# A change to a kernel

A Trainium2 kernel in raw Bass. Each change is traced through the code before it is run; then its result is given, and at the end why.

## The inputs

From the reference program:

~~~python
kernel_name = 'mk_conv_seq_d2_conv_nchw96_r2_b770cd'
~~~

The reference program's inputs, by name, type and shape:

~~~text
x: float32 [4, 48, 128, 128]
L0_conv_norm1_g: float32 [48]
L0_conv_norm1_b: float32 [48]
L0_conv_qkv_w: float32 [144, 48]
L0_conv_qkv_b: float32 [144]
L0_conv_rpb_table: float32 [225, 4]
L0_conv_proj_w: float32 [48, 48]
L0_conv_proj_b: float32 [48]
L0_conv_norm2_g: float32 [48]
L0_conv_norm2_b: float32 [48]
L0_conv_fc1_w: float32 [192, 48]
L0_conv_fc1_b: float32 [192]
L0_conv_fc2_w: float32 [48, 192]
L0_conv_fc2_b: float32 [48]
L0_conv_rel_idx: int32 [64, 64]
L1_conv_w1: float32 [288, 48]
L1_conv_g1: float32 [288]
L1_conv_b1: float32 [288]
L1_conv_m1: float32 [288]
L1_conv_v1: float32 [288]
L1_conv_wd: float32 [288, 1, 3, 3]
L1_conv_gd: float32 [288]
L1_conv_bd: float32 [288]
L1_conv_md: float32 [288]
L1_conv_vd: float32 [288]
L1_conv_w2: float32 [48, 288]
L1_conv_g2: float32 [48]
L1_conv_b2: float32 [48]
L1_conv_m2: float32 [48]
L1_conv_v2: float32 [48]
~~~

## The kernel

This version passes the check below. Parts that the changes do not touch are left out, as marked.

~~~python
from contextlib import ExitStack
import numpy as np
import concourse.bass as bass
from concourse import mybir
F32 = mybir.dt.float32
I32 = mybir.dt.int32
ALU = mybir.AluOpType
ACT = mybir.ActivationFunctionType
AX_X = mybir.AxisListType.X
P = 128
B, C, H, W = 4, 48, 128, 128
WS, NH = 8, 4
HD = C // NH
NT = WS * WS
EPS = 1e-5
ONE = 64
GW = 64
PAIRS = GW // (2 * WS)
TOK = PAIRS * 2 * NT
GROUPS = B * (H // WS) * (W // GW)
VE = HD + 1
MID = 112
HID0 = 4 * C
HID1 = 288
PH, PW = 8, 8
PIN, POUT = (PH + 2) * (PW + 2), PH * PW
PC, PR = 8, 16
PATCHES = PC * PR
MROWS = 112
HALF = PC * PW
SC = HALF + 2
CH = 96
# ... lines 33 to 39 stand in the diff
DUNIT = 16
DEPTHS = CH // DUNIT
def wait(eng, sem, n):
    if not isinstance(n, int) or n >= 1:
        eng.wait_ge(sem, n)
def bc(ap, axis, n):
    a = ap.unsqueeze(axis)
# ... lines 47 to 186 stand in the diff
        sem = lambda n: ctx.enter_context(nc.semaphore(n))
        ident = sb("ident", [P, P])
        eps = sb("eps", [P, 1])
        w_qk, w_v, w_o = sb("w_qk", [P, 112]), sb("w_v", [P, 2 * C]), sb("w_o", [P, 2 * C])
# ... lines 191 to 197 stand in the diff
        cen, cen2 = ([sb(f"{n}{s}", [P, PAIRS, C]) for s in range(2)] for n in ("cen", "cenb"))
        sq = sb("sq", [P, 2 * PAIRS, C])
        xn = [sb(f"xn{s}", [P, PAIRS, ONE]) for s in range(2)]
# ... lines 201 to 203 left out
        kb = [sb(f"kb{s}", [P, 2 * PAIRS, NH, NT]) for s in range(2)]
# ... lines 205 to 209 left out
        on = sb("on", [P, PAIRS, ONE])
        oT = sb("oT", [P, TOK // 2])
        mid = [sb(f"mid{s}", [P, PAIRS, MID]) for s in range(2)]
        psum = ctx.enter_context(nc.psum_tensor("psum1", [P, 8, 512], F32))
        ps_s = psum[:, 0:2, :]
        ps_p = psum[:, 2:4, :]
        ps_k = psum[:, 4:6, 0:TOK // 2]
        ps_a, ps_b = psum[:, 6, :], psum[:, 7, :]
        ps_xT, ps_v, ps_y = ps_a[:, 0:TOK // 2], ps_a[:, 0:PAIRS * C], ps_a[:, TOK // 2:TOK // 2 + PAIRS * C]
# ... lines 219 to 225 stand in the diff
            sem(n) for n in ("sum_done", "cen_done", "sq_done", "sqs_done", "ln_done", "rstd_done", "xn_done"))
        xnT_ready, xnT_copied, qk_ready, q_copied, k_copied = (
            sem(n) for n in ("xnT_ready", "xnT_copied", "qk_ready", "q_copied", "k_copied"))
        v_ready, v_copied, s_ready, top_done, sub_done, exp_done = (
            sem(n) for n in ("v_ready", "v_copied", "s_ready", "top_done", "sub_done", "exp_done"))
        pT_ready, pT_copied, o_ready, rden_done, on_done, oT_ready, oT_copied, y_ready, res_done = (
            sem(n) for n in ("pT_ready", "pT_copied", "o_ready", "rden_done", "on_done", "oT_ready", "oT_copied",
# ... lines 233 to 246 stand in the diff
            return 16 * NH // 2 * (i - s) + 16 * NH
        def halves(t):
            return t.rearrange("q (a e t) -> q e a t", e=2, t=P)
        W_FIXED, FIXED = 3, 23
        def has(g):
            return not isinstance(g, int) or 0 <= g < GROUPS
        def schedule(eng, step):
            for i in range(-4, 6):
                step(i, i % 2)
            with eng.Fori(6, GROUPS - 7, 2) as i:
                step(i, 0)
                step(i + 1, 1)
# ... lines 259 to 264 stand in the diff
            LOADED_INTO = len(constants)
            constants += [(t[...], 0.0) for t in (qa[0], qa[1], qk_row, vb[0], vb[1], kb[0], kb[1], mid[0], mid[1],
                                                  xn[0], xn[1], on, sq)]
            constants += [(t[:, :, C:C + 1], 1.0) for t in (xn[0], xn[1], on)]
            constants += [(vb[s][NT * h:NT * h + NT, :, :, :, VE * h + HD], 1.0) for s in range(2) for h in range(2)]
            for n, (t, value) in enumerate(constants):
                nc.gpsimd.memset(t, value).then_inc(fixed, 1)
                pool.wait_ge(fixed, n + 1)
            assert (LOADED_INTO, len(constants)) == (W_FIXED, FIXED)
        @block.scalar
        def _(act):
            act.wait_ge(fixed, W_FIXED)
            for dst, src in ((ident[:, :], d["ident"]), (qkv_w[0:C, :], d["qkv_wT"]), (qkv_w[ONE:ONE + C, :], d["qkv_wT"]),
                             (qkv_b[:, :], d["qkv_b"]), (ln_g[0:C, :], d["n1_g"]), (ln_g[ONE:ONE + C, :], d["n1_g"]),
                             (ln_b[:, :], d["n1_b"]),
# ... lines 280 to 292 stand in the diff
            dve.wait_ge(fixed, W_FIXED + 3)
            dve.wait_ge(w_loaded, 16 * W_LOADS)
            for s in range(2):
                last = nc.vector.tensor_copy(qa[s][0:NT, :].rearrange("q (n t) -> q n t", n=2 * PAIRS),
                                             bc(ident[0:NT, 0:NT], 1, 2 * PAIRS))
            last.then_inc(ident_put, 1)
            for e in range(2):
                r = slice(ONE * e, ONE * e + C)
                nc.vector.tensor_scalar(w_qk[r, 0:C], qkv_w[r, 0:C], ln_g[r, 0:1], HD ** -0.5, ALU.mult, ALU.mult)\
                    .then_inc(w_ready, 1)
                nc.vector.tensor_scalar(w_qk[r, ONE:ONE + C], qkv_w[r, C:2 * C], ln_g[r, 0:1], None, ALU.mult)\
                    .then_inc(w_ready, 1)
                nc.vector.tensor_scalar(w_v[r, C * e:C * e + C], qkv_w[r, 2 * C:3 * C], ln_g[r, 0:1], None, ALU.mult)\
                    .then_inc(w_ready, 1)
            dve.wait_ge(w_bias, 1)
            nc.vector.tensor_tensor(lnrow[:, :], ps_a[0:1, 0:3 * C], qkv_b[:, :], ALU.add).then_inc(lnrow_put, 1)
# ... lines 309 to 326 stand in the diff
                    sp.dma_start(d["tok_mid"][i - 3], mid[1 - s][:, :, :]).then_inc(stored[1 - s], 16)
                if has(i + 2):
                    sp.wait_ge(k_copied, i + 3)
                    for h in range(NH):
# ... lines 331 to 336 stand in the diff
        @block.tensor
        def _(pe):
            pe.wait_ge(w_ready, 6)
# ... lines 340 to 346 stand in the diff
                        at = 256 * (p % 2) + P * h
                        mm = nc.tensor.transpose(ps_p[:, k, at:at + P], prob[1 - s][:, NH * p + 2 * h:NH * p + 2 * h + 2, :],
                                                 ident[:, :])
                mm.then_inc(pT_ready, 1)
            def step(i, s):
                if has(i):
# ... lines 353 to 355 left out
                    for n in range(2 * PAIRS):
                        p, w = divmod(n, 2)
                        mm = nc.tensor.matmul(ps_s[NT * w:NT * w + NT, p // 2, 256 * (p % 2):256 * (p % 2) + 256],
                                              qa[s][:, NT * n:NT * n + NT], kb[s][:, n, :, :], start=True, stop=True)
                    mm.then_inc(s_ready, 1)
# ... lines 361 to 396 left out
                if has(i - 1):
                    pe.wait_ge(pT_copied, 2 * i)
                    pe.wait_ge(v_copied, i)
                    for p in range(PAIRS):
                        for h in range(2):
                            for w in range(2):
                                at = 2 * VE * (2 * p + h)
                                mm = nc.tensor.matmul(ps_o[NT * w:NT * w + NT, at:at + 2 * VE], probT[:, p, h, NT * w:NT * w + NT],
                                                      vb[1 - s][:, p, h, w, :], start=True, stop=True)
                    mm.then_inc(o_ready, 1)
                if has(i + 1):
                    wait(pe, res_done, i - 1)
                    for a in range(PAIRS // 2):
                        mm = nc.tensor.matmul(ps_v[:, 2 * C * a:2 * C * a + 2 * C], xnT[1 - s][:, P * a:P * a + P], w_v[:, :],
                                              start=True, stop=True)
                    mm.then_inc(v_ready, 1)
            schedule(pe, step)
        @block.vector
        def _(dve):
            def step(i, s):
                if has(i - 2):
                    dve.wait_ge(o_ready, i - 1)
# ... lines 419 to 426 stand in the diff
                    nc.vector.tensor_tensor(on[:, :, 0:C].rearrange("q p (h e) -> q p h e", h=NH), o[:, :, :, 0:HD],
                                            bc(rden[:, :].rearrange("q (p h) -> q p h", h=NH), 3, HD), ALU.mult)\
# ... lines 429 to 440 left out
                if has(i + 4):
                    dve.wait_ge(sum_done, i + 5)
                    nc.vector.scalar_tensor_tensor(cen[s][:, :, :], bc(sums[s][:, :], 2, C), -1.0 / C, x_of(i + 4),
                                                   ALU.mult, ALU.add).then_inc(cen_done, 1)
# ... lines 445 to 513 left out
        def _(pool):
            def step(i, s):
                if has(i - 3):
                    pool.wait_ge(cen2_done, i - 2)
                    pool.wait_ge(sqs_done, i + 3)
                    nc.gpsimd.tensor_tensor(sq[:, PAIRS:2 * PAIRS, :], cen2[1 - s][:, :, :], cen2[1 - s][:, :, :], ALU.mult)\
                        .then_inc(sq2_done, 1)
                if has(i + 3):
                    pool.wait_ge(rstd_done, i + 4)
                    wait(pool, xnT_ready, i + 2)
                    nc.gpsimd.tensor_tensor(xn[1 - s][:, :, 0:C], cen[1 - s][:, :, :], bc(rstd[:, 0:PAIRS], 2, C), ALU.mult)\
                        .then_inc(xn_done, 1)
                if has(i - 3):
                    pool.wait_ge(rstd_done, i + 4)
                    nc.gpsimd.tensor_tensor(mid[1 - s][:, :, 0:C], cen2[1 - s][:, :, :], bc(rstd[:, PAIRS:2 * PAIRS], 2, C), ALU.mult)\
                        .then_inc(mid_done, 1)
                if has(i + 4):
                    pool.wait_ge(cen_done, i + 5)
                    wait(pool, sqs_done, i + 4)
                    nc.gpsimd.tensor_tensor(sq[:, 0:PAIRS, :], cen[s][:, :, :], cen[s][:, :, :], ALU.mult).then_inc(sq_done, 1)
            schedule(pool, step)
def mlp(nc, d, block, room, psum, stored, emptied):
    REST = HID0 - P
    with ExitStack() as ctx:
        used = [0]
        def sb(name, shape):
            size = int(np.prod(shape[1:]))
            at, used[0] = used[0], used[0] + size
            t = room[0:shape[0], at:at + size]
            if len(shape) == 2:
                return t
            axes = "abc"[:len(shape) - 1]
            return t.rearrange(f"q ({' '.join(axes)}) -> q {' '.join(axes)}", **dict(zip(axes, shape[1:])))
        sem = lambda n: ctx.enter_context(nc.semaphore(n))
        ident = sb("ident2", [P, P])
        fc1, bias_row = sb("fc1", [C, HID0]), sb("bias_row", [1, HID0])
        g, b = sb("g2", [C, 1]), sb("b2", [C, 1])
        w1 = sb("w1", [P, HID0])
        w2 = sb("w2", [P, NT])
# ... lines 553 to 562 left out
        fixed, w_loaded, w_bias, w_ready = sem("m_fixed"), sem("m_loaded"), sem("m_bias"), sem("m_ready")
        loaded = [sem(f"mid_loaded{s}") for s in range(2)]
# ... lines 565 to 567 left out
        def has(j):
            return not isinstance(j, int) or 0 <= j < STRIPS
# ... lines 570 to 578 left out
        def _(sp):
            for s in range(2):
                sp.dma_start(mid[s][:, :, :, :].rearrange("q k p e -> q k (p e)"), d["mid_strips"][s])\
                    .then_inc(loaded[s], 16)
            sp.wait_ge(fixed, 1)
            for dst, src in ((ident[:, :], d["ident"]), (fc1[:, :], d["fc1_wT"]), (g[:, :], d["n2_g"]), (b[:, :], d["n2_b"]),
                             (w2[:, 0:C], d["fc2_wT"][0:P, :]), (w2r[0][0:REST, 0:C], d["fc2_wT"][P:HID0, :]),
                             (w2r[1][REST:P, 0:C], d["fc2_wT"][P:HID0, :]), (b1[:, :], d["fc1_b"][0:P, :]),
                             (b1r[0:REST, :], d["fc1_b"][P:HID0, :]), (b1r[REST:P, :], d["fc1_b"][P:HID0, :]),
                             (b2c[0:C, :], d["fc2_b"]), (b2c[ONE:ONE + C, :], d["fc2_b"])):
                sp.dma_start(dst, src).then_inc(w_loaded, 16)
            def load(j, s):
                if has(j):
                    wait(sp, turned, j - 1)
                    sp.dma_start(mid[s][:, :, :, :].rearrange("q k p e -> q k (p e)"),
                                 d["mid_strips"][j]).then_inc(loaded[s], 16)
            def step(j, s):
                load(j + 3, 1 - s)
                if has(j - 1):
                    sp.wait_ge(y_done, j)
                    for k in range(2):
                        x0 = (GW + 1) * k
                        sp.dma_start(d["img_strips"][:, j - 1, :, x0:x0 + GW + 1], y[1 - s][64 * k:64 * k + C, :, k:k + GW + 1])\
                            .then_inc(stored[1 - s], 16)
            schedule(sp, step)
# ... lines 604 to 671 left out
        def _(act):
            act.wait_ge(w_ready, 3)
            def step(j, s):
                if has(j + 1):
                    act.wait_ge(turned, j + 2)
                    nc.scalar.activation(lnT[1 - s][0:C, :, :].rearrange("q k t -> q (k t)"),
                                         ps_t[0:C, :, :].rearrange("q k t -> q (k t)"), ACT.Copy).then_inc(ln_copied, 1)
                if has(j):
                    for k in range(3):
                        act.wait_ge(hid_ready, 3 * j + k + 1)
                        nc.scalar.activation(hid[s][:, k, :], ps_h[:, k, :], ACT.Gelu,
                                             bias=(b1r if k == 2 else b1)[:, 0:1]).then_inc(gelu_done, 1)
            schedule(act, step)
def conv(nc, d):
    with ExitStack() as ctx:
        sb = lambda n, s: ctx.enter_context(nc.sbuf_tensor(n, s, F32))
        sem = lambda n: ctx.enter_context(nc.semaphore(n))
        ident = sb("ident3", [P, P])
        eps = sb("eps3", [P, 1])
        w1 = sb("ew", [P, CHUNKS, CH])
# ... lines 692 to 697 stand in the diff
        PART = 4
        piece = [sb(f"piece{s}", [P, PH + 2, SIDE]) for s in range(SLOTS)]
        xp = [sb(f"xp{s}", [P, PATCHES // 2, PIN]) for s in range(2)]
        h1 = sb("h1", [P, CH, PATCHES])
# ... lines 702 to 705 left out
        mats = [sb(f"mats{s}", [P, TCH, POUT]) for s in range(LOADS)]
        h2T = [sb(f"h2T{s}", [P, 2, PART * POUT]) for s in range(2)]
        y = sb("yc", [P, PR * PH, PC // 2 * PW])
        psum = ctx.enter_context(nc.psum_tensor("psum2", [P, 8, 512], F32))
        ring = [psum[:, s, :] for s in range(4)]
        ps_t = psum[:, 4:6, :]
        ps_y = [psum[:, 6 + s, :] for s in range(2)]
# ... lines 713 to 718 stand in the diff
        img_stored = [sem(f"img_stored{s}") for s in range(2)]
        mlp_gelu, mlp_done = sem("gelu_done"), sem("m_y_done")
        STEPS = [(pc, a, PART) for pc in range(PC // 2) for a in range(0, PR, PART)]
# ... lines 722 to 731 left out
        LEAD = 3
        assert EXPANDS == 2 * NSTEP
        def units_at(n):
            at = 2 * (n + LEAD - 1)
# ... lines 736 to 738 left out
        FIXED = 2 + 5 + 2 + SLOTS + 2 + LOADS + 2 + 2 * SLOTS
# ... lines 740 to 755 left out
        def ready_before_depthwise(k):
            return ready_before_expand(k) + EXPANDS
# ... lines 758 to 770 left out
        block = ctx.enter_context(nc.Block(name="mlp_conv"))
        def cut_piece(hx, j):
            slot, _ = place_of(j)
            src = piece[slot][:, :, :]
            src = bass.AP(src.tensor, src.offset, [list(src.ap[0]), [PW, PC // 2], [SIDE, PH + 2], [1, PW + 2]])
            dst = xp[hx][:, :, :].rearrange("k (c j) (r x) -> k j c r x", j=PR, x=PW + 2)[:, j]
            nc.gpsimd.tensor_copy(dst, src).then_inc(cut, 1)
        def close_borders(pool, hx, h):
            def ones(r):
                at = ONE * r + 32
# ... lines 781 to 786 left out
            last.then_inc(border_set, 1)
            pool.wait_ge(border_set, 2 * h + 1)
            for r in range(2):
# ... lines 790 to 795 stand in the diff
        @block.gpsimd
        def _(pool):
            constants = [(t[...], 0.0) for t in (w1, w2, *c2.values(), *h2T, *piece, *xp)]
# ... lines 799 to 802 left out
            for n, (t, value) in enumerate(constants):
                nc.gpsimd.memset(t, value).then_inc(fixed, 1)
                pool.wait_ge(fixed, n + 1)
            loads = [(ident[:, :], d["ident"]), (w1[0:C, :, :], d["w1T"]), (w1[ONE:ONE + C, :, :], d["w1T"])]
            loads += [(e[n], d[f"bn1_{n}"].partition_broadcast(P)) for n in "gbmv"]
# ... lines 808 to 816 stand in the diff
            pool.wait_ge(y_stored, 32)
            for s in range(2):
                pool.wait_ge(img_stored[s], 32 * (H // WS // 2))
            for j in range(PR):
# ... lines 821 to 824 left out
                    pool.dma_start(piece[slot][ONE * r:ONE * r + C, off:off + hi - lo, :],
                                   d["img_images"][:, 0, lo:hi, HALF // 2 * r:HALF // 2 * r + SIDE]).then_inc(first_loaded, 16)
# ... lines 827 to 834 stand in the diff
                    if j:
                        pool.wait_ge(cut, PR * h + j)
                    else:
                        pool.wait_ge(border_set, 2 * h)
                    cut_piece(h % 2, j)
                close_borders(pool, h % 2, h)
        mlp(nc, d, block, room, psum, img_stored, (mlp_gelu, mlp_done))
# ... lines 842 to 849 stand in the diff
                for j in range(PR):
                    slot, nth = place_of(j)
# ... lines 852 to 857 left out
            def chunk(b, hx, c, last):
                k = number(b, hx, c)
# ... lines 860 to 866 stand in the diff
                if c == CHUNKS - 1:
                    sp.wait_ge(y_done, NSTEP * (k + 1) + 1)
# ... lines 869 to 872 left out
            sp.wait_ge(y_stored, 32 * HALVES + 32)
        @block.tensor
        def _(pe):
            pe.wait_ge(w_ready, 5)
# ... lines 877 to 884 left out
            def expand(k, c, hx, j, copies=None):
                for u in range(2):
                    bank_free(k, j + u)
                for p in range(4):
                    if p == 3 and copies is not None:
                        pe.wait_ge(copied, copies)
                    for u in range(2):
                        rows = slice(ONE * u, ONE * u + ONE)
                        mm = nc.tensor.matmul(ring[(j + u) % 4][0:PIN, p:4 * CH:4], xp[hx][rows, 2 * j + p, :],
                                              w1[rows, c, :], start=True, stop=True)
                        if p == 3:
                            mm.then_inc(unit_ready, 1)
# ... lines 897 to 903 stand in the diff
                        if d == 1 and n == 4:
                            pe.wait_ge(y_done, NSTEP * k + 1)
                        for u in range(2):
                            ch = DUNIT * d + DUNIT // 2 * u + n
                            bank = psum[POUT * u:POUT * u + POUT, 4 * (d % 2) + u + 2 * (n // 4), :]
                            mm = nc.tensor.matmul(bank[:, n % 4:4 * PATCHES:4], mats[ch // TCH][:, ch % TCH, :], h1[:, ch, :],
                                                  start=True, stop=True)
                            if n == DUNIT // 2 - 1:
                                mm.then_inc(unit_ready, 1)
            def first():
                pe.wait_ge(mlp_gelu, 3 * STRIPS)
                pe.wait_ge(mlp_done, STRIPS)
                pe.wait_ge(border_set, 2)
                for j in range(0, EXPANDS, 2):
                    expand(0, 0, 0, j)
            def chunk(b, hx, c, last):
# ... lines 920 to 924 left out
                for n in range(NSTEP + 2):
# ... lines 926 to 931 left out
                    elif n == 1:
                        pe.wait_ge(copied, NSTEP * k + 1)
                    if n >= 2:
                        pe.wait_ge(copied, NSTEP * k + n - 1)
                        if n >= 4:
                            pe.wait_ge(y_done, NSTEP * k + n - 2)
                        for r in range(2):
                            if r == 1:
                                pe.wait_ge(copied, NSTEP * k + min(n, NSTEP))
                            mm = nc.tensor.matmul(ps_y[n % 2][64 * r:64 * r + 64, 0:POUT * STEPS[n - 2][2]], w2[:, c, :],
                                                  h2T[n % 2][:, r, :], start=True, stop=True)
                        mm.then_inc(y_ready, 1)
                    if n < NSTEP:
                        pc, a, m = STEPS[n]
                        for p in range(m):
                            for r in range(2):
                                rows = slice(POUT * r, POUT * r + POUT)
                                mm = nc.tensor.transpose(ps_t[0:CH, r, POUT * p:POUT * p + POUT], h2[rows, PR * pc + a + p, :],
                                                         ident[rows, rows])
                        mm.then_inc(turned, 1)
# ... lines 952 to 961 stand in the diff
                    evacuate_expand(j).then_inc(unit_act, 1)
            def filtered(k):
                for d in range(DEPTHS):
                    act.wait_ge(unit_ready, ready_before_depthwise(k) + 2 * d + 1)
                    for r in range(2):
                        evacuate_depthwise(d, 0, r).then_inc(unit_act, 1)
            def chunk(b, hx, c, last):
                k = number(b, hx, c)
                filtered(k)
                for n in range(NSTEP):
                    if not last:
                        expanded(k + 1, units_at(n))
                    act.wait_ge(turned, NSTEP * k + n + 1)
                    nc.scalar.activation(h2T[n % 2][0:CH, :, :],
                                         ps_t[0:CH, :, 0:POUT * PART], ACT.Copy).then_inc(copied, 1)
            def first():
                expanded(0, range(0, EXPANDS, 2))
                for s in range(2):
                    act.wait_ge(img_stored[s], 32 * (STRIPS // 2))
# ... lines 981 to 1002 stand in the diff
            for at, row in zip((32, ONE + 32), BIAS):
                lanes = slice(at, at + 32)
                last = nc.vector.scalar_tensor_tensor(
                    w1[lanes, :, :], e["b"][lanes, :, :], ident[lanes, row:row + 1], w1[lanes, :, :], ALU.mult, ALU.add)
            last.then_inc(w_ready, 1)
            def expanded(k, which):
                for j in which:
                    dve.wait_ge(unit_ready, ready_before_expand(k) + j + 2)
                    evacuate_expand(j + 1).then_inc(unit_dve, 1)
            def filtered(k):
                for d in range(DEPTHS):
                    dve.wait_ge(unit_ready, ready_before_depthwise(k) + 2 * d + 2)
                    for r in range(2):
                        evacuate_depthwise(d, 1, r).then_inc(unit_dve, 1)
            def add(n, b, hx, c, k):
# ... lines 1018 to 1036 left out
                else:
                    nc.vector.tensor_tensor(dst, src, dst, ALU.add).then_inc(y_done, 1)
# ... lines 1039 to 1051 left out
def block_program(nc, d):
    d["mid_strips"] = d["tok_mid"].rearrange("(j k) q e -> j q k e", k=2)
    d["tok_mid"] = d["tok_mid"].rearrange("g q (p e) -> g q p e", e=MID)
    d["img_strips"] = d["img_mid"].rearrange("c (j r) x -> c j r x", r=WS)
# ... lines 1056 to 1069 stand in the diff
    L0 = lambda n: np.asarray(inputs["L0_conv_" + n])
    L1 = lambda n: np.asarray(inputs["L1_conv_" + n])
    x = np.asarray(inputs["x"])
    groups = x.reshape(B, C, H // WS, WS, W // GW, GW // WS, WS).transpose(0, 2, 4, 1, 5, 3, 6)
    arrays = {
# ... lines 1075 to 1087 stand in the diff
        for n in "gbmv":
            arrays[f"{bn}_{n}"] = L1(n + k)
    for n in ("gd", "bd", "md", "vd"):
        arrays[n] = L1(n)
    arrays = {f"in_{n}": np.ascontiguousarray(a) for n, a in arrays.items()}
# ... lines 1093 to 1100 stand in the diff
    got = run_bass_kernel_spmd(nc, [arrays], core_ids=[0]).results[0]["out"]
    return got.reshape(halves).transpose(0, 3, 4, 1, 2, 5).reshape(B, C, H, W)
~~~

## The check

Each version is built for the chip and then run in the instruction-level simulator with its race detector on. The run must end, and the outputs must be finite and agree with the reference within bounds. A version can fail by a data race, a semaphore race, a deadlock, NaN or inf, wrong values, a read of memory that it has not written, or a refusal by the build. The simulator fills memory that was never written with NaN and refuses most reads of bytes that still belong to an earlier tile.

## Change 1, to the kernel above

~~~diff
--- before.py
+++ after.py
@@ -33,7 +33,6 @@
 CHUNKS = HID1 // CH
 TCH = 32
 LOADS = CH // TCH
-TAPROW = 32
 HALVES = B * 2
 STRIPS = GROUPS // 2
 EXPANDS = PATCHES // 4
@@ -47,140 +46,45 @@
     shape = list(a.shape)
     shape[axis] = n
     return a.broadcast_to(shape)
-def prepare_tables(nc, d, block, scratch, psum, kb, kb_set):
+def find_bias(nc, d, block, scratch, psum):
     ctx = ExitStack()
     sb = lambda n, s, t=F32: ctx.enter_context(nc.sbuf_tensor(n, s, t))
     sem = lambda n: ctx.enter_context(nc.semaphore(n))
     ids = sb("ids", [P, NT * NT], I32)
     table, number = sb("table", [P, 2, NH]), sb("number", [P, 2])
-    taps = sb("taps", [P, HID1])
-    gd, vd, md, bd = (sb(n, [TAPROW + 1, HID1]) for n in ("gd", "vd", "md", "bd"))
-    sd, shift = sb("sd", [TAPROW + 1, HID1]), sb("shift", [TAPROW + 1, HID1])
-    eps = sb("eps_d", [P, 1])
-    size = [POUT * P, CH * POUT]
-    scratch = scratch[:, scratch.shape[1] - size[0] - 2 * size[1]:]
-    places = scratch[:, 0:size[0]].rearrange("q (o i) -> q o i", o=POUT)
-    onehot = scratch[:, size[0]:size[0] + 2 * NT * NT].rearrange("q (t n) -> q t n", t=2)
-    idsf = scratch[:, size[0] + 2 * NT * NT:size[0] + 3 * NT * NT]
-    bias = idsf[0:NH, :]
-    mats = [scratch[:, size[0] + size[1] * k:size[0] + size[1] * (k + 1)].rearrange("q (c o) -> q c o", o=POUT)
-            for k in range(2)]
-    cleared, loaded, ids_loaded, cast = sem("t_cleared"), sem("t_loaded"), sem("ids_loaded"), sem("ids_cast")
-    hot, looked_up, copied, stored, kb_loaded = (
-        sem(n) for n in ("hot", "looked_up", "b_copied", "b_stored", "kb_loaded"))
-    bn_loaded, table_loaded = sem("bn_loaded"), sem("table_loaded")
-    root, scaled = sem("d_root"), sem("d_scaled")
-    mat_ready, copied_v, copied_a = sem("mat_ready"), sem("mat_cv"), sem("mat_ca")
-    mats_stored = [sem(f"mat_stored{k}") for k in range(2)]
-    K = TAPROW + 1
-    UNIT = 4
-    NU = POUT // UNIT
-    BLOCKS = NT * NT // 512
+    scratch = scratch[:, scratch.shape[1] - 3 * NT * NT:]
+    onehot = scratch[:, 0:2 * NT * NT].rearrange("q (t m n) -> q t m n", t=2, n=NT)
+    idsf = scratch[:, 2 * NT * NT:3 * NT * NT]
+    cleared, ids_loaded, table_loaded, cast, hot, looked_up = (
+        sem(n) for n in ("t_cleared", "ids_loaded", "table_loaded", "ids_cast", "hot", "looked_up"))
     @block.gpsimd
     def _(pool):
-        for n, (t, value) in enumerate(((eps[:, :], EPS), (table[:, :, :], 0.0), (taps[:, :], 0.0),
-                                       (places, 0.0))):
-            nc.gpsimd.memset(t, value).then_inc(cleared, 1)
-            pool.wait_ge(cleared, n + 1)
+        nc.gpsimd.memset(table[:, :, :], 0.0).then_inc(cleared, 1)
     @block.sync
     def _(sp):
         for dst, src in ((ids[:, :], d["rel_idx"].partition_broadcast(P)), (number[:, :], d["number"])):
             sp.dma_start(dst, src).then_inc(ids_loaded, 16)
-        for t, n in ((vd, "vd"), (gd, "gd"), (md, "md"), (bd, "bd")):
-            sp.dma_start(t[:, :], d[n].partition_broadcast(K)).then_inc(bn_loaded, 16)
-        sp.wait_ge(cleared, 2)
+        sp.wait_ge(cleared, 1)
         for t, rows in ((0, slice(0, P)), (1, slice(P, d["table"].shape[0]))):
             sp.dma_start(table[0:rows.stop - rows.start, t, :], d["table"][rows, :]).then_inc(table_loaded, 16)
-        sp.wait_ge(cleared, 4)
-        sp.dma_start(taps[0:9, :], d["wd"]).then_inc(loaded, 16)
-        sp.dma_start(places[0:K, :, :], d["places"]).then_inc(loaded, 16)
-        sp.wait_ge(copied, BLOCKS)
-        sp.dma_start(d["rel_bias"], bias).then_inc(stored, 16)
-        sp.wait_ge(stored, 16)
-        sp.wait_ge(*kb_set)
-        for s in range(2):
-            for h in range(NH):
-                src = d["rel_bias"][h].rearrange("(n m) -> n m", m=NT)
-                sp.dma_start(kb[s][0:NT, :, h, :], bc(src, 1, 2 * PAIRS)).then_inc(kb_loaded, 16)
-        for c in range(CHUNKS):
-            sp.wait_ge(copied_v, NU // 2 * (c + 1))
-            sp.wait_ge(copied_a, NU // 2 * (c + 1))
-            for u in range(LOADS):
-                sp.dma_start(d["conv_mats"][LOADS * c + u], mats[c % 2][0:MROWS, TCH * u:TCH * u + TCH, :])\
-                    .then_inc(mats_stored[c % 2], 16)
-    def mats_free(eng, c):
-        if c == 1:
-            eng.wait_ge(stored, 16)
-        if c >= 2:
-            eng.wait_ge(mats_stored[c % 2], 16 * LOADS * (c // 2))
     @block.vector
     def _(dve):
         dve.wait_ge(ids_loaded, 32)
         nc.vector.tensor_copy(idsf, ids[:, :]).then_inc(cast, 1)
         dve.wait_ge(cast, 1)
         for t in range(2):
-            nc.vector.tensor_scalar(onehot[:, t, :], idsf, number[:, t:t + 1], None, ALU.is_equal).then_inc(hot, 1)
-        dve.wait_ge(root, 1)
-        nc.vector.reciprocal(vd[:, :], sd[:, :]).then_inc(scaled, 1)
-        dve.wait_ge(scaled, 1)
-        nc.vector.tensor_tensor(sd[:, :], vd[:, :], gd[:, :], ALU.mult).then_inc(scaled, 1)
-        dve.wait_ge(scaled, 2)
-        nc.vector.tensor_tensor(md[:, :], md[:, :], sd[:, :], ALU.mult).then_inc(scaled, 1)
-        dve.wait_ge(loaded, 32)
-        nc.vector.tensor_tensor(taps[0:9, :], taps[0:9, :], sd[0:9, :], ALU.mult).then_inc(scaled, 1)
-        dve.wait_ge(scaled, 4)
-        nc.vector.tensor_tensor(shift[:, :], bd[:, :], md[:, :], ALU.subtract).then_inc(scaled, 1)
-        dve.wait_ge(scaled, 5)
-        nc.vector.tensor_copy(taps[TAPROW:K, :], shift[0:1, :]).then_inc(scaled, 1)
-        for j in range(0, BLOCKS, 2):
-            dve.wait_ge(looked_up, j + 1)
-            nc.vector.tensor_copy(bias[:, 512 * j:512 * j + 512], psum[0:NH, j, :]).then_inc(copied, 1)
-        for c in range(CHUNKS):
-            mats_free(dve, c)
-            for u in range(NU * c, NU * (c + 1), 2):
-                dve.wait_ge(mat_ready, u + 1)
-                j = UNIT * (u % NU)
-                nc.vector.tensor_copy(mats[c % 2][0:MROWS, :, j:j + UNIT].rearrange("q c o -> q o c"),
-                                      psum[0:MROWS, u % 8, 0:UNIT * CH].rearrange("q (o c) -> q o c", c=CH)).then_inc(copied_v, 1)
-    @block.scalar
-    def _(act):
-        act.wait_ge(bn_loaded, 64)
-        act.wait_ge(cleared, 1)
-        nc.scalar.activation(sd[:, :], vd[:, :], ACT.Sqrt, bias=eps[0:K, :]).then_inc(root, 1)
-        for j in range(1, BLOCKS, 2):
-            act.wait_ge(looked_up, j + 1)
-            nc.scalar.activation(bias[:, 512 * j:512 * j + 512], psum[0:NH, j, :], ACT.Copy).then_inc(copied, 1)
-        for c in range(CHUNKS):
-            mats_free(act, c)
-            for u in range(NU * c + 1, NU * (c + 1), 2):
-                act.wait_ge(mat_ready, u + 1)
-                j = UNIT * (u % NU)
-                nc.scalar.activation(mats[c % 2][0:MROWS, :, j:j + UNIT].rearrange("q c o -> q o c"),
-                                     psum[0:MROWS, u % 8, 0:UNIT * CH].rearrange("q (o c) -> q o c", c=CH), ACT.Copy)\
-                    .then_inc(copied_a, 1)
+            nc.vector.tensor_scalar(onehot[:, t, :, :].rearrange("q m n -> q (m n)"), idsf, number[:, t:t + 1], None, ALU.is_equal)\
+                .then_inc(hot, 1)
     @block.tensor
     def _(pe):
         pe.wait_ge(table_loaded, 32)
         pe.wait_ge(hot, 2)
-        for j in range(BLOCKS):
+        for m in range(NT):
+            half, at = divmod(m, NT // 2)
             for t in range(2):
-                mm = nc.tensor.matmul(psum[0:NH, j, :], table[:, t, :], onehot[:, t, 512 * j:512 * j + 512],
-                                      start=(t == 0), stop=(t == 1))
-            mm.then_inc(looked_up, 1)
-        pe.wait_ge(loaded, 32)
-        pe.wait_ge(scaled, 6)
-        pe.wait_ge(copied, BLOCKS)
-        for u in range(CHUNKS * NU):
-            if u >= 8:
-                pe.wait_ge(copied_a if u % 2 else copied_v, (u - 8) // 2 + 1)
-            c, j = u // NU, UNIT * (u % NU)
-            for k in range(UNIT):
-                mm = nc.tensor.matmul(psum[0:MROWS, u % 8, CH * k:CH * k + CH], places[:, j + k, 0:MROWS],
-                                      taps[:, CH * c:CH * c + CH], start=True, stop=True)
-            mm.then_inc(mat_ready, 1)
-        pe.wait_ge(copied_a, NU // 2 * CHUNKS)
-        pe.wait_ge(copied_v, NU // 2 * CHUNKS)
-    return ctx, kb_loaded, mats_stored
+                mm = nc.tensor.matmul(psum[0:NT, half, at:NH * NT // 2:NT // 2], onehot[:, t, m, :], table[:, t, :], start=(t == 0), stop=(t == 1))
+        mm.then_inc(looked_up, 1)
+    return ctx, looked_up
 def attention(nc, d):
     with ExitStack() as ctx:
         sb = lambda n, s, t=F32: ctx.enter_context(nc.sbuf_tensor(n, s, t))
@@ -191,7 +95,7 @@
         qkv_w, qkv_b = sb("qkv_w", [P, 3 * C]), sb("qkv_b", [1, 3 * C])
         lnrow, qk_row = sb("lnrow", [1, 3 * C]), sb("qk_row", [1, 112])
         ln_g, ln_b = sb("ln_g", [P, 1]), sb("ln_b", [C, 1])
-        scratch = sb("scratch", [P, max(GROUPS * PAIRS * C, POUT * P + 2 * CH * POUT)])
+        scratch = sb("scratch", [P, GROUPS * PAIRS * C])
         xtok = scratch[:, 0:GROUPS * PAIRS * C].rearrange("q (g p c) -> q g p c", g=GROUPS, p=PAIRS)
         sums, sums2 = ([sb(f"{n}{s}", [P, PAIRS]) for s in range(2)] for n in ("sum", "sumb"))
         sq_sums, lnv, rstd = (sb(n, [P, 2 * PAIRS]) for n in ("sqs", "lnv", "rstd"))
@@ -219,7 +123,8 @@
         ps_o, ps_oT = ps_b[:, 0:PAIRS * NH * VE], ps_b[:, TOK // 2:TOK]
         w_loaded, fixed, w_bias, w_ready = sem("w_loaded"), sem("fixed"), sem("w_bias"), sem("w_ready")
         ident_put, lnrow_put, row_put, rows_loaded = sem("ident_put"), sem("lnrow_put"), sem("row_put"), sem("rows_loaded")
-        x_loaded = [sem(f"x_loaded{n}") for n in range(3)]
+        x_loaded = [sem(f"x_loaded{s}") for s in range(2)]
+        bias_put = sem("bias_put")
         stored = [sem(f"mid_stored{s}") for s in range(2)]
         keys_put = [sem(f"keys_put{s}") for s in range(2)]
         sum_done, cen_done, sq_done, sqs_done, ln_done, rstd_done, xn_done = (
@@ -233,14 +138,10 @@
                              "y_ready", "res_done"))
         sum2_done, cen2_done, sq2_done, mid_done = (sem(n) for n in ("sum2_done", "cen2_done", "sq2_done", "mid_done"))
         W_LOADS = 11
-        FREE = (GROUPS * PAIRS * C - POUT * P - 2 * CH * POUT) // (PAIRS * C)
-        X_PARTS = [0, 4, FREE, FREE + 35, FREE + 70, GROUPS]
-        def load_x(eng, part):
-            groups = slice(X_PARTS[part], X_PARTS[part + 1])
-            eng.dma_start(xtok[:, groups, :, :], d["x_tokens"][:, groups, :, :]).then_inc(x_loaded[min(part, 2)], 16)
-        def x_here(eng, g):
-            part = next(n for n in range(len(X_PARTS)) if g < X_PARTS[n + 1])
-            eng.wait_ge(x_loaded[min(part, 2)], 16 if part < 2 else 16 * (len(X_PARTS) - 3))
+        def load_x(eng, g, s):
+            eng.dma_start(xtok[:, bass.ds(g, 1), :, :], d["x_tokens"][:, bass.ds(g, 1), :, :]).then_inc(x_loaded[s], 16)
+        def x_loads(g, s):
+            return 8 * (g - s) + 16
         def x_of(g):
             return xtok[:, bass.ds(g, 1), :, :].rearrange("q g p c -> q (g p) c")
         def keys_of(i, s):
@@ -259,6 +160,15 @@
             for i in range(GROUPS - 6, GROUPS + 3):
                 step(i, i % 2)
         block = ctx.enter_context(nc.Block(name="attention"))
+        bias_ctx, looked_up = find_bias(nc, d, block, scratch, psum)
+        ctx.enter_context(bias_ctx)
+        def put_bias(eng, write, half):
+            eng.wait_ge(looked_up, 1)
+            eng.wait_ge(fixed, FIXED)
+            cols = slice(NT // 2 * half, NT // 2 * half + NT // 2)
+            found = psum[0:NT, half, 0:NH * NT // 2].rearrange("q (h m) -> q h m", h=NH)
+            for s in range(2):
+                write(kb[s][0:NT, :, :, cols], bc(found, 1, 2 * PAIRS)).then_inc(bias_put, 1)
         @block.gpsimd
         def _(pool):
             constants = [(t[...], 0.0) for t in (w_qk, w_v, w_o)]
@@ -280,13 +190,14 @@
                              (w_o[0:C, 0:C], d["proj_wT"]), (w_o[ONE:ONE + C, C:2 * C], d["proj_wT"]),
                              (w_o[C:C + 1, 0:C], d["proj_b"]), (w_o[ONE + C:ONE + C + 1, C:2 * C], d["proj_b"])):
                 act.dma_start(dst, src).then_inc(w_loaded, 16)
-            for part in range(2):
-                load_x(act, part)
+            for g in range(2):
+                load_x(act, g, g)
             act.wait_ge(row_put, 2)
             for e in range(2):
                 row = slice(ONE * e + C, ONE * e + C + 1)
                 act.dma_start(w_qk[row, :], qk_row[:, :]).then_inc(rows_loaded, 16)
                 act.dma_start(w_v[row, C * e:C * e + C], lnrow[:, 2 * C:3 * C]).then_inc(rows_loaded, 16)
+            put_bias(act, lambda dst, src: nc.scalar.activation(dst, src, ACT.Copy), 1)
         @block.vector
         def _(dve):
             nc.vector.memset(eps[:, :], EPS)
@@ -309,18 +220,13 @@
             dve.wait_ge(lnrow_put, 1)
             nc.vector.tensor_scalar(qk_row[:, 0:C], lnrow[:, 0:C], HD ** -0.5, None, ALU.mult).then_inc(row_put, 1)
             nc.vector.tensor_copy(qk_row[:, ONE:ONE + C], lnrow[:, C:2 * C]).then_inc(row_put, 1)
+            put_bias(dve, nc.vector.tensor_copy, 0)
         @block.tensor
         def _(pe):
             pe.wait_ge(w_loaded, 16 * W_LOADS)
             nc.tensor.matmul(ps_a[0:1, 0:3 * C], ln_b[:, :], qkv_w[0:C, :], start=True, stop=True).then_inc(w_bias, 1)
-        tables, kb_loaded, mats_stored = prepare_tables(nc, d, block, scratch, psum, kb, (fixed, FIXED))
-        ctx.enter_context(tables)
         @block.sync
         def _(sp):
-            sp.wait_ge(mats_stored[0], 16 * LOADS * 2)
-            sp.wait_ge(mats_stored[1], 16 * LOADS)
-            for part in range(2, len(X_PARTS) - 1):
-                load_x(sp, part)
             def step(i, s):
                 if has(i - 3):
                     sp.wait_ge(mid_done, i - 2)
@@ -331,6 +237,9 @@
                         r = slice(ONE + HD * h, ONE + HD * h + HD)
                         sp.dma_start(kb[s][r, :, h, :], kk[s][r, :].rearrange("q (n m) -> q n m", m=NT))\
                             .then_inc(keys_put[s], 16)
+                if has(i + 6):
+                    sp.wait_ge(sum_done, i + 5)
+                    load_x(sp, i + 6, s)
             schedule(sp, step)
             for s in range(2):
                 sp.wait_ge(stored[s], 16 * (GROUPS // 2))
@@ -340,7 +249,7 @@
             pe.wait_ge(rows_loaded, 16 * 4)
             pe.wait_ge(ident_put, 1)
             pe.wait_ge(fixed, FIXED)
-            pe.wait_ge(kb_loaded, 16 * 2 * NH)
+            pe.wait_ge(bias_put, 4)
             def turn_probs(i, s, k):
                 for p in range(PAIRS // 2 * k, PAIRS // 2 * (k + 1)):
                     for h in range(2):
@@ -419,8 +328,7 @@
                     o = ps_o.rearrange("q (p h e) -> q p h e", h=NH, e=VE)
                     nc.vector.reciprocal(rden[:, :].rearrange("q (p h) -> q p h", h=NH), o[:, :, :, HD]).then_inc(rden_done, 1)
                 if has(i + 4):
-                    if isinstance(i, int):
-                        x_here(dve, i + 4 if i < 5 else GROUPS - 1)
+                    dve.wait_ge(x_loaded[s], x_loads(i + 4, s))
                     nc.vector.tensor_reduce(sums[s][:, :], x_of(i + 4), AX_X, ALU.add).then_inc(sum_done, 1)
                 if has(i - 2):
                     dve.wait_ge(rden_done, i - 1)
@@ -692,6 +600,7 @@
         w2 = sb("pw", [P, CHUNKS, NT])
         q = {n: sb(f"q_{n}", [CH, C]) for n in "gvt"}
         c2 = {n: sb(f"c_{n}", [P, 1]) for n in "gbmvt"}
+        scale = sb("dscale", [P, HID1])
         SLOTS = 5
         SIDE = HALF // 2 + 2
         BIAS = (C, ONE + C)
@@ -713,6 +622,10 @@
         fixed, w_loaded, root, w_ready = sem("c_fixed"), sem("c_loaded"), sem("c_root"), sem("c_ready")
         piece_loaded, first_loaded, cut, border_set = [sem(f"piece_loaded{s}") for s in range(SLOTS)], sem("first_loaded"), sem("cut"), sem("border_set")
         mats_loaded = [sem(f"mats_loaded{s}") for s in range(LOADS)]
+        mats_scaled, shift_put = sem("mats_scaled"), sem("shift_put")
+        mats_begun = [sem(f"mats_begun{s}") for s in range(LOADS)]
+        dn = {n: mats[-1][0:MROWS, :, :].rearrange("q c o -> q (c o)")[:, HID1 * j:HID1 * j + HID1] for j, n in enumerate("vgmb")}
+        dn["t"] = scale[0:MROWS, :]
         unit_ready, unit_act, unit_dve = sem("unit_ready"), sem("unit_act"), sem("unit_dve")
         turned, copied = sem("c_turned"), sem("c_copied")
         y_ready, y_done, y_stored = sem("c_y_ready"), sem("c_y_done"), sem("c_y_stored")
@@ -790,6 +703,12 @@
                 nc.gpsimd.memset(ones(r)[:, :, 0, 0, :], 0.0)
                 last = nc.gpsimd.memset(ones(r)[:, :, PR - 1, H - PH * (PR - 1) + 1:, :], 0.0)
             last.then_inc(border_set, 1)
+        def scale_mats(pool, k):
+            for s in range(LOADS):
+                pool.wait_ge(*((mats_loaded[s], 16 * k) if k else (mats_begun[s], 16)))
+                at = CH * (k % CHUNKS) + TCH * s
+                m = mats[s][0:MROWS, :, :]
+                nc.gpsimd.tensor_tensor(m, m, bc(scale[0:MROWS, at:at + TCH], 2, POUT), ALU.mult).then_inc(mats_scaled, 1)
         def piece_rows(j):
             lo, hi = max(PH * j - 1, 0), min(PH * j + PH + 1, H)
             return lo, hi, lo - (PH * j - 1)
@@ -808,9 +727,17 @@
             loads += [(w2[0:CH, k, 0:C], d["w2T"][CH * k:CH * k + CH, :]) for k in range(CHUNKS)]
             loads += [(q[n][:, :], d[f"bn2_{n}"].partition_broadcast(CH)) for n in "gv"]
             loads += [(c2[n][r:r + C, :], d[f"bn2_{n}"].rearrange("(c a) -> c a", a=1)) for n in "gbmv" for r in (0, ONE)]
-            assert len(loads) == 20
+            loads += [(dn[n], d[f"{n}d"].partition_broadcast(MROWS)) for n in "vgmb"]
+            assert len(loads) == 24
             for dst, src in loads:
                 pool.dma_start(dst, src).then_inc(w_loaded, 16)
+            for s in range(LOADS - 1):
+                pool.dma_start(mats[s][0:MROWS, :, :], d["taps"][s]).then_inc(mats_begun[s], 16)
+            pool.wait_ge(w_ready, 4)
+            pool.dma_start(scale[PIN:PIN + 1, :], dn["b"][0:1, :]).then_inc(shift_put, 16)
+            pool.wait_ge(shift_put, 16)
+            pool.dma_start(mats[-1][0:MROWS, :, :], d["taps"][LOADS - 1]).then_inc(mats_begun[-1], 16)
+            scale_mats(pool, 0)
             nc.gpsimd.memset(y[:, 0:H // 2, :], 0.0).then_inc(y_done, 1)
             pool.wait_ge(y_done, 1)
             nc.gpsimd.memset(y[:, H // 2:H, :], 0.0).then_inc(y_stored, 32)
@@ -827,8 +754,11 @@
                 pool.wait_ge(first_loaded, 32 * (j + 1))
                 cut_piece(0, j)
             close_borders(pool, 0, 0)
-            for h in range(1, HALVES):
-                pool.wait_ge(unit_ready, ready_before_depthwise(CHUNKS * (h - 1)))
+            for k in range(1, HALVES * CHUNKS):
+                scale_mats(pool, k)
+                h = k // CHUNKS + 1
+                if k % CHUNKS != 1 or h == HALVES:
+                    continue
                 for j in range(PR):
                     slot, _ = place_of(j)
                     pool.wait_ge(piece_loaded[slot], 32 * (PER_HALF[slot] * (h - 1) + nth_in_slot(j) + 1))
@@ -842,8 +772,6 @@
         @block.sync
         def _(sp):
             sp.wait_ge(fixed, FIXED)
-            for s in range(LOADS):
-                sp.dma_start(mats[s][0:MROWS, :, :], d["conv_mats"][s]).then_inc(mats_loaded[s], 16)
             for s in range(2):
                 sp.wait_ge(img_stored[s], 32 * (STRIPS // 2))
             def load_half(b, hx, h):
@@ -860,7 +788,7 @@
                 if not last:
                     for s in range(LOADS):
                         sp.wait_ge(unit_ready, ready_before_depthwise(k) + 2 * DEPTHS // LOADS * (s + 1))
-                        sp.dma_start(mats[s][0:MROWS, :, :], d["conv_mats"][LOADS * ((c + 1) % CHUNKS) + s])\
+                        sp.dma_start(mats[s][0:MROWS, :, :], d["taps"][LOADS * ((c + 1) % CHUNKS) + s])\
                             .then_inc(mats_loaded[s], 16)
                 if c == 0 and more(b, hx):
                     load_half(b + hx, 1 - hx, 2 * b + hx + 1)
@@ -897,7 +825,7 @@
             def depthwise(k):
                 for d in range(DEPTHS):
                     if d % (DEPTHS // LOADS) == 0:
-                        pe.wait_ge(mats_loaded[d // (DEPTHS // LOADS)], 16 * (k + 1))
+                        pe.wait_ge(mats_scaled, LOADS * k + d // (DEPTHS // LOADS) + 1)
                     if d >= 2:
                         emptied(before_depthwise(k) + 2 * (d - 1))
                     for n in range(DUNIT // 2):
@@ -952,10 +880,11 @@
             schedule(pe, first, chunk)
         @block.scalar
         def _(act):
-            act.wait_ge(w_loaded, 16 * 20)
+            act.wait_ge(w_loaded, 16 * 24)
             nc.scalar.activation(e["t"], e["v"], ACT.Sqrt, bias=eps[:, :]).then_inc(root, 1)
             nc.scalar.activation(q["t"][:, :], q["v"][:, :], ACT.Sqrt, bias=eps[0:CH, :]).then_inc(root, 1)
             nc.scalar.activation(c2["t"][:, :], c2["v"][:, :], ACT.Sqrt, bias=eps[:, :]).then_inc(root, 1)
+            nc.scalar.activation(dn["t"], dn["v"], ACT.Sqrt, bias=eps[0:MROWS, :]).then_inc(root, 1)
             def expanded(k, which):
                 for j in which:
                     act.wait_ge(unit_ready, ready_before_expand(k) + j + 1)
@@ -981,22 +910,22 @@
             schedule(act, first, chunk)
         @block.vector
         def _(dve):
-            dve.wait_ge(root, 3)
-            for t, v in ((e, 1), (q, 1), (c2, 1)):
+            dve.wait_ge(root, 4)
+            for t in (e, q, c2, dn):
                 last = nc.vector.reciprocal(t["v"][...], t["t"][...])
             last.then_inc(w_ready, 1)
             dve.wait_ge(w_ready, 1)
-            for t in (e, q, c2):
+            for t in (e, q, c2, dn):
                 last = nc.vector.tensor_tensor(t["t"][...], t["v"][...], t["g"][...], ALU.mult)
             last.then_inc(w_ready, 1)
             dve.wait_ge(w_ready, 2)
-            for t in (e, c2):
+            for t in (e, c2, dn):
                 nc.vector.tensor_tensor(t["m"][...], t["m"][...], t["t"][...], ALU.mult)
             nc.vector.tensor_tensor(w1[:, :, :], w1[:, :, :], e["t"], ALU.mult)
             nc.vector.tensor_tensor(w2[0:CH, :, 0:C], w2[0:CH, :, 0:C], bc(q["t"][:, :], 1, CHUNKS), ALU.mult)\
                 .then_inc(w_ready, 1)
             dve.wait_ge(w_ready, 3)
-            for t in (e, c2):
+            for t in (e, c2, dn):
                 last = nc.vector.tensor_tensor(t["b"][...], t["b"][...], t["m"][...], ALU.subtract)
             last.then_inc(w_ready, 1)
             dve.wait_ge(w_ready, 4)
@@ -1056,14 +985,15 @@
     d["img_images"] = d["img_mid"].rearrange("c (b y) x -> c b y x", b=B)
     attention(nc, d)
     conv(nc, d)
-def tap_places():
-    places = np.zeros((TAPROW + 1, POUT, P), np.float32)
+def placed_taps(wd):
+    taps = wd.reshape(HID1 // TCH, TCH, 9)
+    placed = np.zeros((HID1 // TCH, MROWS, TCH, POUT), np.float32)
     for r in range(PH):
         for c in range(PW):
             for t in range(9):
-                places[t, r * PW + c, (r + t // 3) * (PW + 2) + c + t % 3] = 1
-    places[TAPROW, :, PIN] = 1
-    return places
+                placed[:, (r + t // 3) * (PW + 2) + c + t % 3, :, r * PW + c] = taps[:, :, t]
+    placed[:, PIN] = 1
+    return placed
 def kernel(**inputs):
     from concourse.bacc import Bacc
     from concourse.bass_utils import run_bass_kernel_spmd
@@ -1075,13 +1005,13 @@
         "x_tokens": groups.reshape(GROUPS, C, PAIRS, P).transpose(3, 0, 2, 1),
         "n1_g": L0("norm1_g").reshape(C, 1), "n1_b": L0("norm1_b").reshape(C, 1),
         "qkv_wT": L0("qkv_w").T, "qkv_b": L0("qkv_b").reshape(1, 3 * C),
-        "table": L0("rpb_table"), "rel_idx": L0("rel_idx").reshape(NT * NT),
+        "table": L0("rpb_table"), "rel_idx": L0("rel_idx").T.reshape(NT * NT),
         "proj_wT": L0("proj_w").T, "proj_b": L0("proj_b").reshape(1, C),
         "n2_g": L0("norm2_g").reshape(C, 1), "n2_b": L0("norm2_b").reshape(C, 1),
         "fc1_wT": L0("fc1_w").T, "fc1_b": L0("fc1_b").reshape(HID0, 1),
         "fc2_wT": L0("fc2_w").T, "fc2_b": L0("fc2_b").reshape(C, 1),
-        "w1T": L1("w1").T, "wd": L1("wd").reshape(HID1, 9).T, "w2T": L1("w2").T,
-        "ident": np.eye(P, dtype=np.float32), "places": tap_places(),
+        "w1T": L1("w1").T, "taps": placed_taps(L1("wd")), "w2T": L1("w2").T,
+        "ident": np.eye(P, dtype=np.float32),
         "number": np.arange(2 * P, dtype=np.float32).reshape(2, P).T,
     }
     for k, bn in (("1", "bn1"), ("2", "bn2")):
@@ -1093,8 +1023,7 @@
     nc = Bacc("TRN2", target_bir_lowering=False, num_devices=1)
     d = {n[3:]: nc.dram_tensor(n, a.shape, mybir.dt.from_np(a.dtype), kind="ExternalInput").ap() for n, a in arrays.items()}
     halves = (B, W // HALF, 2, C, H, HALF // 2)
-    for n, shape in (("conv_mats", (HID1 // TCH, MROWS, TCH, POUT)), ("rel_bias", (NH, NT * NT)),
-                     ("tok_mid", (GROUPS, P, PAIRS * MID)), ("img_mid", (C, B * H, W + 2))):
+    for n, shape in (("tok_mid", (GROUPS, P, PAIRS * MID)), ("img_mid", (C, B * H, W + 2))):
         d[n] = nc.dram_tensor(n, shape, F32, kind="Internal").ap()
     d["out"] = nc.dram_tensor("out", (B * 4, C, H * HALF // 2), F32, kind="ExternalOutput").ap()
     block_program(nc, d)
~~~

### Trace

1. Hunks in order.
- `TAPROW` is removed.
- `prepare_tables` becomes `find_bias`: `onehot` and `idsf` in the tail of `scratch`, matmuls into PSUM banks 0 and 1, `looked_up`.
- `scratch` is resized; `x_loaded` has two semaphores; `bias_put` is new.
- `load_x` and `x_loads` work per group.
- `put_bias` writes `kb` from PSUM, on ACT (half 1) and DVE (half 0).
- The `prepare_tables` call and SP's waits on `mats_stored` go; SP loads group i+6 in `step`.
- PE waits on `bias_put`; DVE waits on `x_loaded[s]`.
- `conv`: `scale`, `dn` (aliasing `mats[-1]` and `scale`), `scale_mats`, 24 loads, a new Pool loop, `mats_scaled` on PE, ACT and DVE constants.
- Host: `placed_taps`, `rel_idx` transposed.

2. Constants. GROUPS = 4·16·2 = 128, PAIRS = 4, so one group is 192 columns and `scratch` has 24576. The tail of 3·4096 = 12288 columns starts at column 12288, which is group 64. `onehot` covers groups 64 to 106, `idsf` groups 106 to 127. CHUNKS = 3, LOADS = 3, HALVES = 8, DEPTHS = 6.

3. Can an x load overwrite `onehot` or `idsf` while it is read? SP loads group 64 at i = 58, after `sp.wait_ge(sum_done, i + 5)` = 63. DVE raises `sum_done` in `step`, after its `put_bias` has passed `eng.wait_ge(looked_up, 1)`, which the last lookup matmul raises. That chain closes it.

4. Lookup in PSUM. For m = 0, `half, at` = 0, 0 and the output is `psum[0:64, 0, 0:128:32]`, columns 0, 32, 64, 96; for m = 63 it is bank 1, columns 31, 63, 95, 127. The pair t = 0, 1 is issued back to back, so no other `start=True` falls inside a group. The Trainium skill, PSUM — Partial Sum Buffer, states that a first matmul clears bits and not data, so finished columns survive. Column 32h + at matches `"q (h m) -> q h m"`. With the transposed `rel_idx`, `onehot[q, t, m, n]` tests rel_idx[n, m], so partition n receives table[rel_idx[n, m], h], the layout the old `"(n m) -> n m"` gave.

5. `put_bias`. DVE reads bank 0 and writes `cols` 0:32; ACT reads bank 1 and writes 32:64: different banks, disjoint bytes. `eng.wait_ge(fixed, FIXED)` orders both after the `kb` memsets. Two engines times two slots give 4, and `pe.wait_ge(bias_put, 4)` is the full count, so `ps_s` (banks 0, 1) is rewritten only after both reads. SP's key DMAs write partitions 64 and up of `kb`, after `k_copied`. No cycle arises: PE runs the lookup (needing `hot`, `table_loaded`) before the `w_bias` matmul, and DVE produces `hot` first.

6. `x_loaded` counts. `x_loads(g, s)` = 8(g − s) + 16. At i = −4, g = 0, s = 0: 16; at i = −3, g = 1: 16; at i = −2, g = 2: 32; g = 127: 1024 = 64 loads·16. Can two loads be in flight on one semaphore? SP issues group 2 at i = −4 only after `sum_done` ≥ 1, which follows DVE's wait for 16 on `x_loaded[0]`. Group i+6 always waits for the reduce of group i+4, so one load per slot is in flight. In the `Fori` the largest i+1 is 121, giving group 127, still in range. DVE at step i+2 needs SP's step i, which needs only the other engines' step i and earlier work, so nothing circles.

7. Removed waits in attention. The old tail `pe.wait_ge(copied_a, …)` and `pe.wait_ge(copied_v, …)` freed all eight banks; now the lookup uses only banks 0 and 1, closed in step 5. `ps_a` is bank 6, read into `lnrow` before `rows_loaded`.

8. `dn` in `mats[2]`. Four rows of 288 = 1152 columns fit in 32·64 = 2048. FIXED counts LOADS memsets, and Pool waits `fixed` after each before issuing the loads. ACT waits for all 24 loads (384), then writes `scale[0:112]`; its bias `eps[0:MROWS]` starts at partition 0 like the input. The DVE chain reciprocal, mult, mult, subtract is separated by waits on `w_ready` 1, 2, 3. The increments sit on the last instruction of each group; for group 3 the `dn["m"]` write precedes the incrementing `w2` instruction on the same engine, which is two instructions later.

9. Pool prologue. `pool.wait_ge(w_ready, 4)` follows the subtract on `dn["b"]`. The DMA then writes `scale[100:101]`, last read by DVE in group 3, before 4. Is `w_ready` ≥ 4 ambiguous? Only DVE increments it in order. `pool.wait_ge(shift_put, 16)` precedes the load over `mats[-1]`, so the read of `dn["b"]` has ended. `scale_mats(pool, 0)` waits `mats_begun[s]` 16 each. Row 100 of the taps is 1, times the shift, as the old places·taps product gave; rows 101 to 111 are 0 times a finite scale. `placed[:, row, :, col]` has shape (9, 32), equal to `taps[:, :, t]`. GpSimd operands are all SBUF. Does Pool's early wait stall the MLP? ACT's square roots come after `mlp`'s ACT program, so `w_ready` 4 arrives late. The printed MLP lines wait on what `mlp` names `fixed`, `turned`, `y_done`, `w_ready` and `hid_ready`; its lines 604 to 671 are left out. Pool's later work feeds only the conv phase.

10. `mats` per chunk. SP loads slot s for chunk k+1 after `unit_ready` ≥ `ready_before_depthwise(k)` + 4(s+1), when PE has finished depths 2s and 2s+1. That load is number k+1 on `mats_loaded[s]`, since chunk 0 used `mats_begun`; `16 * k` matches for k = 1 (16) and k = 23 (368). PE waits `mats_scaled` 3k + s + 1: 1, 2, 3 for k = 0 and 72 for k = 23, s = 2; Pool gives 24·3 = 72 in order. The next load of a slot follows PE's read, which follows the scaling. `at` = 96(k % 3) + 32s matches `taps[3c + s]`.

11. Removed wait `pool.wait_ge(unit_ready, ready_before_depthwise(CHUNKS * (h - 1)))`. The cut for half h now runs at k = 1, 4, …, 19 (h = 1 to 7); k = 22 gives h = 8 and is skipped. Can the cut overwrite `xp[h % 2]` while expansions of half h−2 read it? `scale_mats(pool, k)` with k = 3(h−1)+1 waited `mats_loaded[2]` ≥ 16k, a DMA that SP issued after `unit_ready` ≥ `ready_before_depthwise(3(h−1))` + 12, a stronger condition than the one removed. For deadlock: SP in chunk 3(h−1) issues the mats loads, then `load_half` (c == 0), and the cut needs those pieces. PE's depthwise of chunk k needs only `scale_mats(k)`, already done before the cut; `scale_mats(k+1)` follows the cut, and expansion of half h, two chunks on, needs it. The waits inside `load_half` are left out.

12. Pool neighbours. `scale_mats` touches `mats` and `scale`; the following memsets touch `y` and the cuts `piece` and `xp`, so no Pool instruction reads what the previous one wrote. Space: `scale` adds 1152 bytes per partition to `conv`, whose total cannot be formed; attention loses `taps` and the batch-norm tiles.

13. Weighing. No printed line shows an unordered access, an ambiguous count or a cycle. The riskiest new access is the cut into `xp` without its direct wait, closed through `pool.wait_ge(mats_loaded[s], 16 * k)` and SP's `unit_ready` wait; next is the reuse of `mats[-1]`, closed by `pool.wait_ge(shift_put, 16)`. The version is expected to pass, with residual risk in SBUF space for `scale` and in omitted lines.

Verdict before the run: it passes the check (chance of passing: 66 in 100).

### Result

The version failed with a data race.

~~~text
RaceCondition: Serialization hazard (Pool instruction with Q7 core 0 writing SBUF partitions 32-47 then Pool instruction with Q7 core 2 writing SBUF partitions 32-47): the earlier instruction is Pool instruction #680 and engine Pool is only synchronized with Pool instructions through #678 when the current instruction issues; two Q7 cores both reading, or both writing, the same 16 SBUF partitions at the same time can corrupt data and hang the Pool engine (seen on trn2 hardware). Make the Pool engine wait for the earlier instruction's completion before it issues the current one.
Earlier instruction:
I-2566 :  PL Memset out=[dt.float32@xp1_set+206390:[[6400, 32], [1600, 4], [1, 10]]] mode=Const constant=0 
Current instruction:
I-2570 :  PL TensorTensor wait:S[mats_loaded0]>=32 out=[dt.float32@mats0_set:[[2048, 112], [1, 2048]]] in=[dt.float32@mats0_set:[[2048, 112], [1, 2048]], dt.float32@dscale_set+192:[[288, 112], [1, 32], [0, 64]]] op=AluOpType.mult  update:S[mats_scaled]++1
~~~

## Trying a fix

The earlier instruction is the `memset` of `ones(0)[:, :, PR - 1, 9:, :]` in `close_borders` for `h` = 1: 206390 = 32·6400 + 1590, so it starts at partition 32 of `xp1` and Q7 core 0 writes 32-47. The current one is `scale_mats(pool, 2)` (column 192, `mats_loaded0` >= 32) from partition 0, where core 2 writes 32-47. Nothing waits for the second `border_set` increment in between; before the change the next Pool work was `cut_piece`, behind `pool.wait_ge(border_set, 2 * h)`. Putting `scale_mats(pool, k)` first in the new loop sets it off. After half 0 PE's `pe.wait_ge(border_set, 2)` orders it indirectly. The repair must wait for the border memsets after every half, the last included, so the end of `close_borders` is the place.

~~~diff
--- before.py
+++ after.py
@@ -704,4 +704,5 @@
                 last = nc.gpsimd.memset(ones(r)[:, :, PR - 1, H - PH * (PR - 1) + 1:, :], 0.0)
             last.then_inc(border_set, 1)
+            pool.wait_ge(border_set, 2 * h + 2)
         def scale_mats(pool, k):
             for s in range(LOADS):
~~~

`border_set` rises twice per half, so `2 * h + 2` is the full count after `close_borders(pool, hx, h)`. Both increments come from Pool memsets already issued, so the wait cannot deadlock. Every later `scale_mats` then starts with the shifted-core memsets finished; it and `cut_piece` both start at partition 0, so their cores agree. No space is added. The remaining risk is a later race or wrong values that this error hid, likely in left-out lines. Chance of passing: 84 in 100.

The patched version passed the check.

The run confirms that the wait removes the reported overlap and that no further fault shows; the patched version was not run on a chip. It cures the fault and gives up only the overlap of Pool's next scaling with the border memsets. "must wait for the border memsets after every half" is too wide: half 0 was already ordered. That both increments come from memsets is likely, since the first one's instruction is left out.

## Why change 1 failed

The rule comes from the message: two Q7 cores must not both read, or both write, the same 16 partitions at once, whatever the tensors, and each core's share is counted from the operand's start partition. The message says that this can corrupt data and hang the Pool engine, as seen on trn2 hardware.

The trace in hindsight. Step 12 went wrong: "the following memsets touch `y` and the cuts `piece` and `xp`, so no Pool instruction reads what the previous one wrote." It listed only what follows `scale_mats` and never what precedes it, the closing memsets of the trip before. It also assumed that different tensors and no read-after-write make two Pool instructions safe. The printed `at = ONE * r + 32` shows memsets that start off partition 0, against `mats[s][0:MROWS]`, which starts at 0.

Step 11 followed the removed `unit_ready` wait but not the `border_set` wait, which the new loop reaches only before the first cut. So step 13 wrongly found no unordered access in the printed lines and ranked the wrong access as riskiest. The condition that step 11 gives for the cut into `xp` does hold, as do the counts of step 10. Step 1 says that `scratch` is resized, but only its expression changes: the old `max` of 24576 and 20480 columns was already 24576. This had no part in the failure.

To carry over. When a change inserts a GpSimd instruction into an existing Pool stream, unroll the loop and find the Pool instructions before it that may still be running, as well as those after it. The one before need not be the direct neighbour: here the memsets for `r` = 1 stand between the two that the message names. If two of them start at different partitions, so that different cores both read or both write the same 16 partitions, check that a wait, direct or through another engine, shows the earlier one to be complete, even when they touch different tensors.
